# Cross-partition weight maxima moved from Pool all-reduces to PE transposes, DVE reductions and ones-matmuls, with the waits and ordering around them

A Trainium2 kernel in raw Bass, reviewed for correctness before it was run.

## The reference

~~~python
import numpy as np
import jax
import jax.numpy as jnp
def _softmax(x, axis=-1):
    return jax.nn.softmax(x, axis=axis)
def _gelu(x):
    return jax.nn.gelu(x, approximate=True)
def _silu(x):
    return jax.nn.silu(x)
def _sigmoid(x):
    return jax.nn.sigmoid(x)
def _layernorm(x, axis=-1, eps=1e-05):
    m = jnp.mean(x, axis=axis, keepdims=True)
    v = jnp.var(x, axis=axis, keepdims=True)
    return (x - m) / jnp.sqrt(v + eps)
def _scatter_add(tgt, idx, src, axis=0):
    return tgt.at[idx].add(src)
def _segment_sum(src, seg, n):
    return jax.ops.segment_sum(src, seg, n)
kernel_name = 'mk_seq_preln_d1_jaxref_r8_a25073'
def setup_inputs(seed: int=0):
    np.random.seed(seed)
    _w = jnp.asarray
    def _L0_attn_setup():
        import jax, jax.numpy as jnp
        import numpy as np
        N_HEADS = 16
        N_KV_HEADS = 4
        HEAD_DIM = 128
        D_MODEL = 256
        SINK = 4
        WINDOW = 32
        B, T = (2, 256)
        def _sink_window_mask(t: int) -> jnp.ndarray:
            pos = jnp.arange(t)
            q = pos[:, None]
            k = pos[None, :]
            return (k <= q) & ((k < SINK) | (k >= q - WINDOW + 1))
        def _masked_softmax(scores: jnp.ndarray, mask: jnp.ndarray) -> jnp.ndarray:
            floor = jnp.finfo(scores.dtype).min
            ms = jnp.where(mask, scores, floor)
            row_max = jnp.max(ms, axis=-1, keepdims=True)
            row_max = jnp.where(jnp.isfinite(row_max), row_max, jnp.zeros_like(row_max))
            ex = jnp.exp(ms - row_max) * mask.astype(scores.dtype)
            denom = jnp.maximum(jnp.sum(ex, axis=-1, keepdims=True), 1e-09)
            return ex / denom
        key = jax.random.key(seed)
        k0, k1, k2, k3, k4 = jax.random.split(key, 5)
        s = 1.0 / np.sqrt(D_MODEL)
        return {'x': jax.random.normal(k0, (B, T, D_MODEL), dtype=jnp.float32), 'wq': jax.random.normal(k1, (N_HEADS * HEAD_DIM, D_MODEL), dtype=jnp.float32) * s, 'wk': jax.random.normal(k2, (N_KV_HEADS * HEAD_DIM, D_MODEL), dtype=jnp.float32) * s, 'wv': jax.random.normal(k3, (N_KV_HEADS * HEAD_DIM, D_MODEL), dtype=jnp.float32) * s, 'wo': jax.random.normal(k4, (D_MODEL, N_HEADS * HEAD_DIM), dtype=jnp.float32) * s}
    _L0_attn_in = _L0_attn_setup()
    def _L0_ffn_setup():
        import jax, jax.numpy as jnp
        import numpy as np
        QMAX = 127.0
        QMIN = -128.0
        key = jax.random.key(seed)
        k1, k2, k3 = jax.random.split(key, 3)
        B, N, D, O = (4, 512, 256, 256)
        x = jax.random.normal(k1, (B, N, D), dtype=jnp.float32)
        weight = jax.random.normal(k2, (O, D), dtype=jnp.float32)
        bias = jax.random.normal(k3, (O,), dtype=jnp.float32)
        return {'x': x, 'weight': weight, 'bias': bias}
    _L0_ffn_in = _L0_ffn_setup()
    _d = {'L0_attn_x': _L0_attn_in['x'], 'L0_attn_wq': _L0_attn_in['wq'], 'L0_attn_wk': _L0_attn_in['wk'], 'L0_attn_wv': _L0_attn_in['wv'], 'L0_attn_wo': _L0_attn_in['wo'], 'L0_ffn_weight': _L0_ffn_in['weight'], 'L0_ffn_bias': _L0_ffn_in['bias']}
    _x0 = _d['L0_attn_x']
    _d['L0_attn_x'] = jax.random.normal(jax.random.fold_in(jax.random.key(seed), 1), (16, 256, 256), dtype=_x0.dtype)
    del _x0
    return _d
def reference(L0_attn_x, L0_attn_wq, L0_attn_wk, L0_attn_wv, L0_attn_wo, L0_ffn_weight, L0_ffn_bias):
    def _L0_attn_ref(x, wq, wk, wv, wo):
        import jax, jax.numpy as jnp
        import numpy as np
        N_HEADS = 16
        N_KV_HEADS = 4
        HEAD_DIM = 128
        D_MODEL = 256
        SINK = 4
        WINDOW = 32
        B, T = (2, 256)
        def _sink_window_mask(t: int) -> jnp.ndarray:
            pos = jnp.arange(t)
            q = pos[:, None]
            k = pos[None, :]
            return (k <= q) & ((k < SINK) | (k >= q - WINDOW + 1))
        def _masked_softmax(scores: jnp.ndarray, mask: jnp.ndarray) -> jnp.ndarray:
            floor = jnp.finfo(scores.dtype).min
            ms = jnp.where(mask, scores, floor)
            row_max = jnp.max(ms, axis=-1, keepdims=True)
            row_max = jnp.where(jnp.isfinite(row_max), row_max, jnp.zeros_like(row_max))
            ex = jnp.exp(ms - row_max) * mask.astype(scores.dtype)
            denom = jnp.maximum(jnp.sum(ex, axis=-1, keepdims=True), 1e-09)
            return ex / denom
        b, t, _ = x.shape
        group = N_HEADS // N_KV_HEADS
        q = (x @ wq.T).reshape(b, t, N_HEADS, HEAD_DIM).transpose(0, 2, 1, 3)
        k = (x @ wk.T).reshape(b, t, N_KV_HEADS, HEAD_DIM).transpose(0, 2, 1, 3)
        v = (x @ wv.T).reshape(b, t, N_KV_HEADS, HEAD_DIM).transpose(0, 2, 1, 3)
        k_full = jnp.repeat(k, group, axis=1)
        v_full = jnp.repeat(v, group, axis=1)
        scores = jnp.einsum('bhtd,bhsd->bhts', q, k_full) / np.sqrt(HEAD_DIM)
        mask = _sink_window_mask(t)[None, None, :, :]
        attn = _masked_softmax(scores.astype(jnp.float32), mask).astype(x.dtype)
        out = jnp.einsum('bhts,bhsd->bhtd', attn, v_full)
        out = out.transpose(0, 2, 1, 3).reshape(b, t, N_HEADS * HEAD_DIM)
        return out @ wo.T
    def _L0_ffn_ref(x, weight, bias):
        import jax, jax.numpy as jnp
        import numpy as np
        QMAX = 127.0
        QMIN = -128.0
        w_max = jnp.clip(jnp.max(jnp.abs(weight), axis=1, keepdims=True), 1e-08, None)
        w_scale = w_max / QMAX
        w_q = jnp.clip(jnp.round(weight / w_scale), QMIN, QMAX).astype(jnp.int8)
        w_scale = w_scale.squeeze(1).astype(jnp.float32)
        x_max = jnp.max(jnp.abs(x), axis=2, keepdims=True)
        x_scale = jnp.maximum(x_max / QMAX, 1e-12)
        x_q = jnp.clip(jnp.round(x / x_scale), QMIN, QMAX).astype(jnp.int8)
        acc = jnp.einsum('bnd,od->bno', x_q.astype(jnp.int32), w_q.astype(jnp.int32))
        y = acc.astype(jnp.float32) * x_scale.astype(jnp.float32) * w_scale[None, None, :]
        y = y + bias
        return y.astype(x.dtype)
    x = L0_attn_x
    x = x + _L0_attn_ref(_layernorm(x, axis=-1), L0_attn_wq, L0_attn_wk, L0_attn_wv, L0_attn_wo)
    x = x + _L0_ffn_ref(_layernorm(x, axis=-1), L0_ffn_weight, L0_ffn_bias)
    return x
_drawn_inputs = setup_inputs
def setup_inputs(seed=0):
    import zlib
    import numpy as np
    out = dict(_drawn_inputs(seed))
    spreads = {}
    factors = {}
    for name, (base, spread) in spreads.items():
        noise = np.random.default_rng([zlib.crc32(name.encode()), seed]).standard_normal(out[name].shape)
        drawn = base * np.exp(spread * noise) if base else spread * noise
        out[name] = jnp.asarray(drawn.astype(out[name].dtype))
    for name, factor in factors.items():
        out[name] = (out[name] * factor).astype(out[name].dtype)
    return out
~~~

## The kernel before

This version passed the check below.

Parts that the change does not touch are left out, as marked.

~~~python
from contextlib import ExitStack
import concourse.bass as bass
from concourse import mybir
F32 = mybir.dt.float32
F16 = mybir.dt.float16
BF16 = mybir.dt.bfloat16
I32 = mybir.dt.int32
ALU = mybir.AluOpType
ACT = mybir.ActivationFunctionType
AX = mybir.AxisListType
B, T, D = 16, 256, 256
H, KV, HD = 16, 4, 128
NT = 9
STEP, WIN, KEYS = 28, 32, 64
P_UP = 32768.0
MAGIC = 12582912.0
NU = B * KV
GROUPS = [(0, 3), (3, 6), (6, 9)]
CHUNKS = [(0, 5), (5, 9)]
PAIRS = [(0, 0), (0, 1), (1, 0)]
BANK_Q = (0, 1)
BANK_S = (2, 3)
BANK_PT, BANK_KV = 2, 3
BANK_O = (4, 5)
BANK_F = 6
BANK_OUT = 7
KV_TILE = ((0, 0), (1, 0), (1, 1), (0, 1))
# ... lines 28 to 41 left out
WINDOW_COPIES = 2 * len(window_pieces()) + 2
def build(nc, x_d, wq_d, wk_d, wv_d, wo_d, wf_d, bias_d, mask_d, idh_d, idb_d, idf_d, out_d):
    with ExitStack() as ctx:
        def sb(name, shape, dt):
            return ctx.enter_context(nc.sbuf_tensor(name, shape, dt))
        def sem(name):
            return ctx.enter_context(nc.semaphore(name))
        X = sb("X", [128, 2 * B, D], F32)
# ... lines 50 to 58 left out
        idb = sb("idb", [128, 128], BF16)
        idf = sb("idf", [128, 128], F32)
        big = sb("big", [128, KV, 1024], F32)
        pool16 = sb("pool16", [128, 8192], F16)
        wo32 = pool16[:, :].bitcast(F32).rearrange("p (g n) -> p g n", g=KV)
        small = sb("small", [128, 2, 1024], F32)
        amo = sb("amo", [128, KV], F32)
        mag = sb("mag", [128, 1024], BF16)
        wf = sb("wf", [128, 2, D], F32)
        wfr = sb("wfr", [128, 2, D], F32)
        wfi = sb("wfi", [128, 2, D], BF16)
        ones = sb("ones", [128, 128], F32)
        diag = sb("diag", [128, 2, 128], F32)
        am = sb("am", [128, 7], F32)
        amx = sb("amx", [128, 7], F32)
        up = sb("up", [128, 7], F32)
        dn = sb("dn", [128, 7], F32)
        esc = sb("esc", [128, KV], F32)
        nsc = sb("nsc", [128, KV], F32)
        osc = sb("osc", [128, 1], F32)
        ft = sb("ft", [128, 8], F32)
        cst = sb("cst", [128, 4], F32)
        st = sb("st", [128, 2, 2, 6], F32)
        mv = sb("mv", [128, 2, 2, 2], F32)
# ... lines 83 to 90 left out
        VW = [VW0[:, :, :, :],
# ... lines 92 to 98 left out
        E = sb("E", [128, 2, NT, KEYS], F32)
        Pn = small[:, :, 0:NT * KEYS].rearrange("p u (s k) -> p u s k", k=KEYS)
        PP = sb("PP", [128, 2, NT, 2, KEYS], F16)
        PT = sb("PT", [128, 2, 1024], F16)
        OT = pool16[:, 0:4096].rearrange("p (u l h t) -> p u l h t", u=2, l=2, h=4)
# ... lines 104 to 113 left out
        banks = [ctx.enter_context(nc.psum_tensor(f"ps{i}", [128, 512], F32)) for i in range(8)]
        def half(i, dt):
            return banks[i][:, :].bitcast(dt)
        ld_x = [sem(f"ld_x{b}") for b in range(B)]
        ld_q = [sem(f"ld_q{g}") for g in range(KV)]
        ld_o = [sem(f"ld_o{g}") for g in range(KV)]
        ld_k, ld_v, ld_mask = sem("ld_k"), sem("ld_v"), sem("ld_mask")
        ld_idf, ld_idh, ld_idb = sem("ld_idf"), sem("ld_idh"), sem("ld_idb")
        ld_wf, ld_b = sem("ld_wf"), sem("ld_b")
        vw = [sem("vw0"), sem("vw1")]
        out = [sem("out0"), sem("out1")]
        w_ps, wf_ps = sem("w_ps"), sem("wf_ps")
        xt_ps, k_ps, v_ps, q_ps = sem("xt_ps"), sem("k_ps"), sem("v_ps"), sem("q_ps")
        s_ps, pt_ps, o_ps, out_ps = sem("s_ps"), sem("pt_ps"), sem("o_ps"), sem("out_ps")
        ft_ps, fm_ps = sem("ft_ps"), sem("fm_ps")
        peak, w_h, ln_h = sem("peak"), sem("w_h"), sem("ln_h")
        k_h, v_h, q_h, expd = sem("k_h"), sem("v_h"), sem("q_h"), sem("expd")
        p_h, o_h = sem("p_h"), sem("o_h")
        cst_ok, ln_st, ln_xn, xt_ok = sem("cst_ok"), sem("ln_st"), sem("ln_xn"), sem("xt_ok")
        w_s, w_l, w_mo, osc_ok, esc_ok = sem("w_s"), sem("w_l"), sem("w_mo"), sem("osc_ok"), sem("esc_ok")
        k_l, v_l, q_l = sem("k_l"), sem("v_l"), sem("q_l")
        s_m, s_mx, s_nb, p_r = sem("s_m"), sem("s_mx"), sem("s_nb"), sem("p_r")
        pt_ok, o_l, o_h2 = sem("pt_ok"), sem("o_l"), sem("o_h2")
        f_x2, f_st, f_xn, f_s, f_xr, f_xq = (sem("f_x2"), sem("f_st"), sem("f_xn"), sem("f_s"),
                                             sem("f_xr"), sem("f_xq"))
        f_t, f_y, f_z, wf_s, p_dve = sem("f_t"), sem("f_y"), sem("f_z"), sem("wf_s"), sem("p_dve")
        ln_rs, ln_l, w_ar, p_n, p_l = sem("ln_rs"), sem("ln_l"), sem("w_ar"), sem("p_n"), sem("p_l")
        f_rs, f_o, f_xb = sem("f_rs"), sem("f_o"), sem("f_xb")
        W_ORDER = ("k", "v", "q0", "q1", "q2", "q3", "o0", "o1", "o2", "o3")
        L_ORDER = ("k", "q0", "v", "q1", "q2", "q3", "o0", "o1", "o2", "o3")
        def w_at(name, j):
            return 2 * W_ORDER.index(name) + j + 1
        def l_at(name, j=1):
            return 2 * L_ORDER.index(name) + j + 1
        W_BANKS = {"k": (4, 5), "v": (6, 7), "q0": (0, 1), "q1": (4, 5), "q2": (4, 5), "q3": (4, 5),
                   "o0": (6, 1), "o1": (6, 1), "o2": (6, 1), "o3": (6, 1)}
        W_INTO = {"k": (WkT, 0, 4), "v": (WvT, 0, 5), "q0": (WqT, 0, 0), "q1": (WqT, 512, 1),
                  "q2": (WqT, 1024, 2), "q3": (WqT, 1536, 3)}
        def w_halves(name, j):
            if name[0] == "o":
                g = int(name[1])
                hs = slice(4 * g + 2 * j, 4 * g + 2 * j + 2)
                return WoT[:, hs, 0, :], WoT[:, hs, 1, :], 6
            wt, at, c = W_INTO[name]
            r0 = at + 256 * j
            return wt[:, :, 0, r0:r0 + 256], wt[:, :, 1, r0:r0 + 256], c
        def w_bank(name, j):
            return banks[W_BANKS[name][j]][:, :].rearrange("p (k r) -> p k r", k=2)
        S_KV, S_Q0, S_Q, S_O = 4, 8, 12, 16
        x_v = x_d.rearrange("b (t p) d -> b p t d", p=128)
        out_v = out_d.rearrange("b (t p) d -> b p t d", p=128)
        wq_v = wq_d.rearrange("(g t p) d -> g p t d", g=KV, p=128)
        wo_v = wo_d.rearrange("(t p) (g n) -> g p t n", p=128, g=KV)
        b_v = bass.AP(bias_d.tensor, bias_d.offset, [[0, 128], [1, D]])
        def q_views(p, f):
            src = bass.AP(banks[BANK_Q[f]], 0, [[512, 128], [256, 2], [STEP, NT], [1, 32]])
            dst = [bass.AP(Qs, ((p * 2 + l) * NT * 128) + 64 * f, [[4 * NT * 128, 128], [32, 2], [128, NT], [1, 32]])
                   for l in range(2)]
            return src, dst
        def k_views(b, f):
            src = bass.AP(banks[BANK_KV], 0, [[512, 128], [256, 2], [STEP, 8], [1, KEYS - 4]])
            snk = bass.AP(banks[BANK_KV], 0, [[512, 128], [256, 2], [0, 8], [1, 4]])
            return src, snk, [Kw[:, b % 2, 2 * f:2 * f + 2, l] for l in range(2)]
        def v_bank(b, t):
            return {(0, 0): 6, (0, 1): 7, (1, 1): 6}.get((b, t), BANK_KV)
# ... lines 179 to 189 left out
        def _(sp):
            def load_x(b):
                sp.dma_start(X[:, 2 * b:2 * b + 2, :], x_v[b]).then_inc(ld_x[b], 16)
            def v_windows(b):
                p = b % 2
                sp.wait_ge(v_l, 2 * b + 2)
                if b > 1:
                    sp.wait_ge(o_ps, 12 * (b - 1))
                elif b == 1:
                    sp.wait_ge(w_ps, w_at("q3", 1))
                sinks = Vn[0:4, 0, :, :].rearrange("p l n -> p (l n)").unsqueeze(1).to_broadcast([4, 8, 1024])
                sp.dma_start(VW[p][0:4, :, :, :].rearrange("p w l n -> p w (l n)"), sinks).then_inc(vw[p], 16)
# ... lines 202 to 205 left out
            def store(b):
                p = b % 2
                sp.wait_ge(f_o, 2 * b + 2)
                sp.dma_start(out_v[b], yo[:, p]).then_inc(out[p], 16)
            sp.dma_start(idf[:, :], idf_d).then_inc(ld_idf, 16)
            sp.dma_start(idh[:, :], idh_d).then_inc(ld_idh, 16)
            load_x(0)
# ... lines 213 to 216 left out
            for g in range(KV):
                sp.dma_start(big[:, g, :].rearrange("p (t d) -> p t d", d=D), wq_v[g]).then_inc(ld_q[g], 16)
            load_x(1)
            sp.dma_start(mask[:, :, :], mask_d).then_inc(ld_mask, 16)
# ... lines 221 to 241 left out
        def _(pe):
            def w_transpose(name, src, js=(0, 1)):
                for j in js:
                    for n in range(4):
                        if name[0] == "o":
                            piece = src[:, (n % 2) * 512 + (2 * j + n // 2) * 128:(n % 2) * 512 + (2 * j + n // 2) * 128 + 128]
                        else:
                            piece = src[:, (2 * j + n % 2) * D + (n // 2) * 128:(2 * j + n % 2) * D + (n // 2) * 128 + 128]
                        t = pe.transpose(banks[W_BANKS[name][j]][:, n * 128:n * 128 + 128], piece, idf[:, :])
                    t.then_inc(w_ps, 1)
            def wo_transpose(g):
                pe.wait_ge(ld_o[g], 16)
                if g == 1:
                    pe.wait_ge(v_l, 4)
                elif g:
                    pe.wait_ge(w_l, l_at(f"o{g - 1}", 0))
                w_transpose(f"o{g}", wo32[:, g, :], (0,))
                pe.wait_ge(q_l, 2 * (g + 2) + 2)
                w_transpose(f"o{g}", wo32[:, g, :], (1,))
            def x_transpose(b):
                pe.wait_ge(ln_l, b + 1)
                if b == 1:
                    pe.wait_ge(v_l, 1)
                elif b == 2:
                    pe.wait_ge(w_l, l_at("o2", 0))
                elif b == 3:
# ... lines 268 to 295 left out
            def q_fill(u, f):
# ... lines 297 to 307 left out
                for j in range(2):
                    h = 4 * g + 2 * f + j
                    n = 0
                    for k in range(2):
                        for wl, xl in PAIRS:
                            n += 1
                            a = pe.matmul(banks[BANK_Q[f]][:, j * 256:j * 256 + 256], WqT[:, k, wl, h * 128:h * 128 + 128],
                                          xT[:, b % 2, k, xl, :], start=(n == 1), stop=(n == 6))
                a.then_inc(q_ps, 1)
            def scores(u):
                b, g = divmod(u, KV)
                p = u % 2
                pe.wait_ge(q_l, 2 * u + 2)
                if g in (0, 2):
                    pe.wait_ge(k_l, 2 * b + g // 2 + 1)
                for c, (s0, s1) in enumerate(CHUNKS):
                    if c == 0 and u == NU - 1:
                        pe.wait_ge(s_m, 2 * u - 1)
                    elif c == 0 and u > 1:
                        pe.wait_ge(pt_ok, u - 1)
                    if c == 1 and u == 0:
                        pe.wait_ge(k_l, 1)
                    if c == 1 and u > 0:
                        kv_free(u - 1)
                    for s in range(s0, s1):
                        w = max(s - 1, 0)
                        for n, (ql, kl) in enumerate(PAIRS):
                            a = pe.matmul(banks[BANK_S[c]][:, (s - s0) * KEYS:(s - s0 + 1) * KEYS],
                                          Qs[:, p, ql, s * 128:s * 128 + 128], Kw[:, b % 2, g, kl, w, :],
                                          start=(n == 0), stop=(n == 2))
                    a.then_inc(s_ps, 1)
            def kv_free(t):
                if t < 3:
                    pe.wait_ge((k_l, k_l, v_l)[t], (2, 3, 3)[t])
                elif t // KV + 1 < B:
                    kind, n = KV_TILE[t % KV]
                    pe.wait_ge(v_l if kind else k_l, 2 * (t // KV + 1) + n + 1)
                else:
                    pe.wait_ge(s_m, 2 * t + 2)
# ... lines 347 to 363 left out
            def p_transpose(u):
                p = u % 2
                pe.wait_ge(p_l, u + 1) if u < NU - 1 else pe.wait_ge(p_dve, 2)
                if u < NU - 2:
                    pe.wait_ge(s_m, 2 * u + 3 if u < NU - 3 else 2 * NU - 1)
                else:
                    pe.wait_ge(pt_ok, u)
# ... lines 371 to 431 left out
            def ffn_weights():
# ... lines 433 to 435 left out
                for k in range(2):
                    for t in range(2):
                        a = pe.transpose(v[:, k, t * 128:t * 128 + 128], wfi[:, t, k * 128:k * 128 + 128], idb[:, :])
                a.then_inc(wf_ps, 1)
                pe.wait_ge(q_l, 2 * 8 + 1)
                pe.matmul(banks[0][:, 0:256], ones[:, :], diag[:, :, :].rearrange("p t o -> p (t o)"),
                          start=True, stop=True).then_inc(wf_ps, 1)
            pe.wait_ge(ld_idf, 16)
            pe.wait_ge(ld_k, 16)
            w_transpose("k", small[:, 0, :])
            pe.wait_ge(ld_v, 16)
            w_transpose("v", small[:, 1, :])
            pe.wait_ge(ld_idh, 16)
            x_transpose(0)
            pe.wait_ge(ld_q[0], 16)
            w_transpose("q0", big[:, 0, :])
            pe.wait_ge(xt_ok, 1)
            pe.wait_ge(w_l, l_at("k"))
            k_fill(0, 0)
            q_fill(0, 0)
            q_fill(0, 1)
            pe.wait_ge(ld_q[1], 16)
            w_transpose("q1", big[:, 1, :])
            pe.wait_ge(w_l, l_at("v"))
            v_fill(0, 0)
            v_fill(0, 1)
            for t in range(NU - 2):
                b, g = divmod(t, KV)
                back, more = t > 1, b + 1 < B
                last, mm = at(9, t), at(10, t)
                scores(t)
                if more and g == 0:
                    x_transpose(b + 1)
                q_fill(t + 1, 0)
                if back:
                    pv(t - 2, 0)
                    pv(t - 2, 1)
                    pv(t - 2, 2)
                if mm is not None:
                    ffn_mm(mm)
                q_fill(t + 1, 1)
                if t < 2:
                    pe.wait_ge(w_l, l_at(f"q{t + 1}"))
                    pe.wait_ge(ld_q[t + 2], 16)
                    w_transpose(f"q{t + 2}", big[:, t + 2, :])
                if t == 7:
                    ffn_weights()
                if more:
                    kv_fill(t)
                if last is not None:
                    ffn_t(last)
                if t > 0:
                    p_transpose(t - 1)
                if back:
                    if t == 2:
                        pe.wait_ge(v_l, 2)
                    out_proj(t - 2)
                if 1 <= t <= 4:
                    wo_transpose(t - 1)
            u = NU - 2
            scores(u)
            q_fill(u + 1, 0)
            q_fill(u + 1, 1)
            pv(u - 2, 0)
            pv(u - 2, 1)
# ... lines 501 to 525 left out
        def _(act):
            def weight_sum(n, dst, src, loaded):
                act.wait_ge(loaded, 16)
                if n:
                    act.wait_ge(peak, n)
                act.activation(mag[:, :], src, ACT.Abs, accum_out=dst).then_inc(peak, 1)
            def w_high(name):
                for j in range(2):
                    hi, _, c = w_halves(name, j)
                    act.wait_ge(w_ps, w_at(name, j))
                    act.wait_ge(w_s, {4: S_KV, 5: S_KV, 0: S_Q0, 6: S_O}.get(c, S_Q))
                    act.activation(hi, w_bank(name, j), ACT.Copy, scale=up[:, c:c + 1]).then_inc(w_h, 1)
            def ln_split(b):
# ... lines 539 to 547 left out
            def v_high(b, t):
                act.wait_ge(v_ps, 2 * b + t + 1)
                if b and t == 0:
                    act.wait_ge(vw[(b - 1) % 2], 16 * WINDOW_COPIES * ((b - 1) // 2 + 1))
                act.activation(Vn[:, t, 0, :], banks[v_bank(b, t)][:, :], ACT.Copy).then_inc(v_h, 1)
            def q_high(u, f):
                src, dst = q_views(u % 2, f)
                act.wait_ge(q_ps, 2 * u + f + 1)
                act.activation(dst[0], src, ACT.Copy).then_inc(q_h, 1)
            def exps(u, s0, s1):
                p = u % 2
                if s0 == 0:
                    act.wait_ge(s_nb, u + 1)
                    if u > 1:
                        act.wait_ge(p_n, u - 1)
                for s in range(s0, s1):
                    a = act.activation(E[:, p, s, :], Sm[:, s, :], ACT.Exp, bias=nb[:, p, s:s + 1],
# ... lines 565 to 567 left out
            def p_high(u):
                p = u % 2
                if u < NU - 1:
                    act.wait_ge(p_n, u + 1)
                else:
                    act.wait_ge(p_dve, 1)
# ... lines 574 to 576 left out
            def o_high(u, gi):
                src, cols = o_view(u, gi)
                act.wait_ge(o_ps, 3 * u + gi + 1)
                if gi == 0 and u > 1:
                    act.wait_ge(out_ps, u - 1)
                act.activation(OT[:, u % 2, 0, :, cols], src, ACT.Copy, scale=1.0 / P_UP).then_inc(o_h, 1)
            weight_sum(0, am[:, 4:5], small[:, 0, :], ld_k)
            weight_sum(1, am[:, 5:6], small[:, 1, :], ld_v)
            ln_split(0)
            weight_sum(2, am[:, 0:1], big[:, 0, :], ld_q[0])
            w_high("k")
            w_high("v")
            w_high("q0")
            weight_sum(3, am[:, 1:2], big[:, 1, :], ld_q[1])
            k_high(0, 0)
            weight_sum(4, am[:, 2:3], big[:, 2, :], ld_q[2])
            q_high(0, 0)
            weight_sum(5, am[:, 3:4], big[:, 3, :], ld_q[3])
            q_high(0, 1)
            ln_split(1)
            w_high("q1")
            v_high(0, 0)
            v_high(0, 1)
            weight_sum(6, amo[:, 0:1], wo32[:, 0, :], ld_o[0])
            for t in range(NU - 2):
                b, g = divmod(t, KV)
                before, back, more = t > 0, t > 1, b + 1 < B
# ... lines 604 to 660 left out
        def _(dve):
# ... lines 662 to 668 left out
            def ln_norm(b):
                p = b % 2
                dve.wait_ge(ln_rs, 2 * b + 2)
                if b:
                    dve.wait_ge(ln_l, b)
                for t in range(2):
                    dve.tensor_scalar(xn[:, t, :], X[:, 2 * b + t, :], mv[:, p, t, 0:1], rs[:, p, t, 0:1],
                                      ALU.subtract, ALU.mult).then_inc(ln_xn, 1)
            def x_evac(b):
                dve.wait_ge(xt_ps, b + 1)
                dve.tensor_copy(xT[:, b % 2].rearrange("p k l t -> p (k l t)"),
                                half(BANK_KV if b == 0 else BANK_F, F16)).then_inc(xt_ok, 1)
            def k_low(b, f):
                src, snk, dst = k_views(b, f)
# ... lines 683 to 685 left out
            def v_low(b, t):
                dve.wait_ge(v_h, 2 * b + t + 1)
                dve.tensor_tensor(Vn[:, t, 1, :], banks[v_bank(b, t)][:, :], Vn[:, t, 0, :], ALU.subtract).then_inc(v_l, 1)
            def q_low(u, f):
                src, dst = q_views(u % 2, f)
                dve.wait_ge(q_h, 2 * u + f + 1)
                dve.tensor_tensor(dst[1], src, dst[0], ALU.subtract).then_inc(q_l, 1)
            def s_max(u):
# ... lines 694 to 704 left out
                dve.wait_ge(s_m, 2 * u + 2)
                dve.tensor_reduce(mx[:, p, :], Sm[:, :, :], AX.X, ALU.max).then_inc(s_mx, 1)
                dve.wait_ge(s_mx, u + 1)
                if u == 0:
                    dve.wait_ge(esc_ok, 2)
                dve.tensor_scalar(nb[:, p, :], mx[:, p, :], nsc[:, u % KV:u % KV + 1], -3.0e38,
                                  ALU.mult, ALU.max).then_inc(s_nb, 1)
            def probs(u):
                p = u % 2
                dve.wait_ge(expd, u + 1)
                dve.tensor_scalar(sg[:, p, :], sm[:, p, :], 1e-9, 1.0 / P_UP, ALU.max, ALU.mult).then_inc(p_r, 1)
                dve.wait_ge(p_r, 2 * u + 1)
                dve.reciprocal(rr[:, p, :], sg[:, p, :]).then_inc(p_r, 1)
# ... lines 718 to 720 left out
            def o_high(u, gi):
                src, cols = o_view(u, gi)
                dve.wait_ge(o_ps, 3 * u + gi + 1)
                if gi == 0:
                    dve.wait_ge(out_ps, u - 1)
                dve.tensor_scalar(OT[:, u % 2, 0, :, cols], src, 1.0 / P_UP, None, ALU.mult).then_inc(o_h2, 1)
            def o_low(u, gi):
                src, cols = o_view(u, gi)
# ... lines 729 to 732 left out
                dve.scalar_tensor_tensor(OT[:, u % 2, 1, :, cols], src, 1.0 / P_UP, OT[:, u % 2, 0, :, cols],
                                         ALU.mult, ALU.subtract).then_inc(o_l, 1)
            def ffn_residual(b):
                x2 = X[:, 2 * b:2 * b + 2, :]
# ... lines 737 to 739 left out
                dve.scalar_tensor_tensor(x2, banks[BANK_OUT][:, :].rearrange("p (t d) -> p t d", t=2), osc[:, 0:1],
                                         x2, ALU.mult, ALU.add).then_inc(f_x2, 1)
            def ffn_stats(b):
                dve.wait_ge(f_x2, b + 1)
# ... lines 744 to 747 left out
            def ffn_norm(b):
                dve.wait_ge(f_rs, 2 * b + 2)
                for t in range(2):
                    dve.tensor_scalar(xn2[:, t, :], X[:, 2 * b + t, :], mv2[:, t, 0:1], rs2[:, t, 0:1],
                                      ALU.subtract, ALU.mult).then_inc(f_xn, 1)
                dve.wait_ge(f_xn, 2 * b + 2)
                dve.tensor_reduce(fx[:, 0:2], xn2[:, :, :], AX.X, ALU.max, apply_absolute_value=True).then_inc(f_s, 1)
                dve.wait_ge(f_s, 3 * b + 1)
                dve.tensor_scalar(fx[:, 2:4], fx[:, 0:2], 1.0 / 127.0, 1e-12, ALU.mult, ALU.max).then_inc(f_s, 1)
                dve.wait_ge(f_s, 3 * b + 2)
                dve.reciprocal(fx[:, 4:6], fx[:, 2:4]).then_inc(f_s, 1)
            def ffn_quant(b):
                dve.wait_ge(f_s, 3 * b + 3)
                for t in range(2):
                    dve.tensor_scalar(xr[:, t, :], xn2[:, t, :], fx[:, 4 + t:5 + t], MAGIC, ALU.mult, ALU.add).then_inc(f_xr, 1)
                dve.wait_ge(f_xr, 2 * b + 2)
                if b:
                    dve.wait_ge(ft_ps, b)
                dve.tensor_scalar(xq[:, :, :], xr[:, :, :], MAGIC, 127.0, ALU.subtract, ALU.min).then_inc(f_xq, 1)
            def ffn_t_evac(b):
                dve.wait_ge(ft_ps, b + 1)
# ... lines 769 to 771 left out
            def ffn_out(b):
                dve.wait_ge(fm_ps, b + 1)
                if b:
                    dve.wait_ge(f_o, 2 * b - 1)
                for t in range(2):
                    dve.scalar_tensor_tensor(y[:, t, :], banks[BANK_F][:, t * 256:t * 256 + 256], fx[:, 2 + t:3 + t],
                                             wsrow[:, :], ALU.mult, ALU.mult).then_inc(f_y, 1)
                    if b == B - 1:
                        dve.wait_ge(f_y, 2 * b + t + 1)
                        dve.wait_ge(f_xb, 1)
                        dve.tensor_tensor(yo[:, b % 2, t, :], yo[:, b % 2, t, :], y[:, t, :], ALU.add).then_inc(f_z, 1)
            def scales(c0, c1, n, reduced):
                cs = slice(c0, c1)
                dve.wait_ge(w_ar, reduced)
                dve.tensor_scalar(amx[:, cs], amx[:, cs], 1e-30, 1e30, ALU.max, ALU.min).then_inc(w_s, 1)
                dve.wait_ge(w_s, n + 1)
                dve.tensor_scalar(dn[:, cs].bitcast(I32), amx[:, cs].bitcast(I32), 0x7F800000, None,
                                  ALU.bitwise_and).then_inc(w_s, 1)
                dve.wait_ge(w_s, n + 2)
                dve.tensor_scalar(dn[:, cs], dn[:, cs], 1.0 / 2048.0, None, ALU.mult).then_inc(w_s, 1)
                dve.wait_ge(w_s, n + 3)
                dve.reciprocal(up[:, cs], dn[:, cs]).then_inc(w_s, 1)
            def w_low(name):
                for j in range(2):
                    hi, lo, c = w_halves(name, j)
                    dve.wait_ge(w_h, w_at(name, j))
                    dve.scalar_tensor_tensor(lo, w_bank(name, j), up[:, c:c + 1], hi, ALU.mult, ALU.subtract).then_inc(w_l, 1)
            def ffn_weight_scale():
                f = ft
                dve.wait_ge(ld_wf, 16)
                dve.tensor_reduce(f[:, 2:4], wf[:, :, :], AX.X, ALU.max, apply_absolute_value=True).then_inc(wf_s, 1)
                dve.wait_ge(wf_s, 1)
                dve.tensor_scalar(f[:, 2:4], f[:, 2:4], 1e-8, None, ALU.max).then_inc(wf_s, 1)
                dve.wait_ge(wf_s, 2)
                dve.tensor_scalar(f[:, 4:6], f[:, 2:4], 1.0 / 127.0, None, ALU.mult).then_inc(wf_s, 1)
                dve.wait_ge(wf_s, 3)
                dve.scalar_tensor_tensor(f[:, 6:8], f[:, 4:6], -128.0, f[:, 2:4], ALU.mult, ALU.add).then_inc(wf_s, 1)
                dve.wait_ge(wf_s, 4)
                dve.tensor_tensor(f[:, 6:8], f[:, 6:8], f[:, 4:6], ALU.add).then_inc(wf_s, 1)
                dve.wait_ge(wf_s, 5)
                dve.scalar_tensor_tensor(f[:, 4:6], f[:, 6:8], 1.0 / 127.0, f[:, 4:6], ALU.mult, ALU.add).then_inc(wf_s, 1)
                dve.wait_ge(wf_s, 6)
                dve.reciprocal(f[:, 6:8], f[:, 4:6]).then_inc(wf_s, 1)
            def ffn_weight_round():
                f = ft
                dve.wait_ge(wf_s, 7)
                for t in range(2):
                    dve.tensor_scalar(diag[:, t, :], idf[:, :], f[:, 4 + t:5 + t], None, ALU.mult).then_inc(wf_s, 1)
                for t in range(2):
                    dve.tensor_scalar(wfr[:, t, :], wf[:, t, :], f[:, 6 + t:7 + t], MAGIC, ALU.mult, ALU.add).then_inc(wf_s, 1)
                dve.wait_ge(wf_s, 11)
                dve.tensor_scalar(wfi[:, :, :], wfr[:, :, :], MAGIC, 127.0, ALU.subtract, ALU.min).then_inc(wf_s, 1)
            def ffn_weights():
                dve.wait_ge(wf_ps, 1)
                dve.tensor_copy(WfT[:, :, :], half(BANK_F, BF16)[:, 0:512].rearrange("p (k o) -> p k o", k=2)).then_inc(wf_s, 1)
                dve.wait_ge(wf_ps, 2)
                dve.tensor_copy(wsrow[:, :], banks[0][:, 0:256]).then_inc(wf_s, 1)
            dve.memset(cst[:, 0:2], 1e-5).then_inc(cst_ok, 1)
            dve.memset(cst[:, 2:4], -0.5).then_inc(cst_ok, 1)
            dve.memset(ones[:, :], 1.0).then_inc(cst_ok, 1)
            ln_stats(0)
            ln_norm(0)
            scales(4, 6, 0, 1)
            w_low("k")
            scales(0, 1, S_KV, 2)
            x_evac(0)
            w_low("q0")
            w_low("v")
            k_low(0, 0)
            ln_stats(1)
            q_low(0, 0)
            q_low(0, 1)
            ln_norm(1)
            scales(1, 4, S_Q0, 3)
            dve.wait_ge(w_s, S_Q)
            dve.tensor_scalar(esc[:, :], dn[:, 0:4], dn[:, 4:5], 1.0 / (HD ** 0.5), ALU.mult, ALU.mult).then_inc(esc_ok, 1)
            dve.wait_ge(esc_ok, 1)
            dve.tensor_scalar(nsc[:, :], esc[:, :], -1.0, None, ALU.mult).then_inc(esc_ok, 1)
            w_low("q1")
            for t in range(NU - 2):
                b, g = divmod(t, KV)
                before, back, more = t > 0, t > 1, b + 1 < B
                done, norm, quant, last, mm = (at(n, t) for n in (6, 7, 8, 9, 10))
                if before:
                    probs(t - 1)
                s_max(t)
                if t == 0:
                    v_low(0, 0)
                    v_low(0, 1)
                if more and g == 0:
                    x_evac(b + 1)
                if t == 1:
                    dve.wait_ge(peak, 10)
                    dve.tensor_reduce(am[:, 6:7], amo[:, :], AX.X, ALU.max).then_inc(w_mo, 1)
                q_low(t + 1, 0)
                if t == 1:
                    scales(6, 7, S_Q, 4)
                    dve.wait_ge(w_s, S_O)
                    dve.tensor_tensor(osc[:, :], dn[:, 5:6], dn[:, 6:7], ALU.mult).then_inc(osc_ok, 1)
                if done is not None:
                    ffn_residual(done)
                if back:
                    o_low(t - 2, 0)
                    o_low(t - 2, 1)
                    o_low(t - 2, 2)
                q_low(t + 1, 1)
                if t == 0:
                    w_low("q2")
                if t == 1:
                    w_low("q3")
                if done is not None:
                    ffn_stats(done)
                if norm is not None:
# ... lines 885 to 932 left out
            p = (u + 1) % 2
            dve.wait_ge(p_r, 2 * NU)
            dve.wait_ge(p_l, NU - 2)
            dve.tensor_tensor(Pn[:, p], E[:, p], rr[:, p, :].unsqueeze(2).to_broadcast([128, NT, KEYS]),
                              ALU.mult).then_inc(p_dve, 1)
            pt_evac(u)
            dve.wait_ge(p_h, NU)
            dve.tensor_tensor(PP[:, p, :, 1, :], Pn[:, p], PP[:, p, :, 0, :], ALU.subtract).then_inc(p_dve, 1)
            ffn_norm(B - 2)
# ... lines 942 to 949 left out
            ffn_residual(B - 1)
            ffn_stats(B - 1)
            ffn_out(B - 2)
            ffn_norm(B - 1)
            ffn_quant(B - 1)
            ffn_t_evac(B - 1)
            ffn_out(B - 1)
        @block.gpsimd
        def _(pool):
            def all_reduce(c0, c1):
                pool.partition_all_reduce(amx[:, c0:c1], am[:, c0:c1], 128, bass.bass_isa.ReduceOp.max).then_inc(w_ar, 1)
            def ln_rstd(b):
                p = b % 2
                pool.wait_ge(ln_st, 4 * b + 4)
                pool.tensor_tensor(rs[:, p, :, 1], mv[:, p, :, 1], cst[:, 0:2], ALU.add).then_inc(ln_rs, 1)
                pool.wait_ge(ln_rs, 2 * b + 1)
                pool.tensor_tensor(rs[:, p, :, 0], rs[:, p, :, 1], cst[:, 2:4], ALU.pow).then_inc(ln_rs, 1)
            def ln_low(b):
                pool.wait_ge(ln_h, b + 1)
                pool.tensor_tensor(xhl[:, :, 1, :], xn[:, :, :], xhl[:, :, 0, :], ALU.subtract).then_inc(ln_l, 1)
            def f_rstd(b):
                pool.wait_ge(f_st, 4 * b + 4)
                pool.tensor_tensor(rs2[:, :, 1], mv2[:, :, 1], cst[:, 0:2], ALU.add).then_inc(f_rs, 1)
                pool.wait_ge(f_rs, 2 * b + 1)
                pool.tensor_tensor(rs2[:, :, 0], rs2[:, :, 1], cst[:, 2:4], ALU.pow).then_inc(f_rs, 1)
            def p_norm(u):
                p = u % 2
                pool.wait_ge(p_r, 2 * u + 2)
                if u > 1:
                    pool.wait_ge(p_l, u - 1)
                pool.tensor_tensor(Pn[:, p], E[:, p], rr[:, p, :].unsqueeze(2).to_broadcast([128, NT, KEYS]),
                                   ALU.mult).then_inc(p_n, 1)
            def p_low(u):
                p = u % 2
                pool.wait_ge(p_h, u + 1)
                pool.tensor_tensor(PP[:, p, :, 1, :], Pn[:, p], PP[:, p, :, 0, :], ALU.subtract).then_inc(p_l, 1)
            def add_bias(b, to):
                pool.wait_ge(ld_b, 16)
                if b > 1:
                    pool.wait_ge(out[b % 2], 16 * (b // 2))
                return pool.tensor_tensor(yo[:, b % 2], to, brow[:, :].unsqueeze(1).to_broadcast([128, 2, D]), ALU.add)
            def ffn_store(b):
                pool.wait_ge(f_y, 2 * b + 2)
                add_bias(b, y[:, :, :]).then_inc(f_o, 1)
                pool.wait_ge(f_o, 2 * b + 1)
                pool.tensor_tensor(yo[:, b % 2], yo[:, b % 2], X[:, 2 * b:2 * b + 2, :], ALU.add).then_inc(f_o, 1)
            pool.wait_ge(cst_ok, 3)
            ln_rstd(0)
            pool.wait_ge(peak, 2)
            all_reduce(4, 6)
            ln_low(0)
            pool.wait_ge(peak, 3)
            all_reduce(0, 1)
            pool.wait_ge(peak, 6)
            all_reduce(1, 4)
            ln_rstd(1)
            ln_low(1)
            for t in range(NU - 2):
                b, g = divmod(t, KV)
                done, kept = at(6, t), at(11, t)
                if t:
                    p_norm(t - 1)
                if t == 1:
                    pool.wait_ge(w_mo, 1)
                    all_reduce(6, 7)
                if t:
                    p_low(t - 1)
                if kept is not None:
                    ffn_store(kept)
                if t == 3 or (g == 2 and t > 2 and b + 2 < B):
                    ln_low(b + 2)
                if done is not None:
                    f_rstd(done)
                if g == 0 and b + 2 < B:
                    ln_rstd(b + 2)
            p_norm(NU - 3)
            p_low(NU - 3)
            ffn_store(B - 3)
            f_rstd(B - 2)
# ... lines 1029 to 1045 left out
_INS = ["L0_attn_x", "L0_attn_wq", "L0_attn_wk", "L0_attn_wv", "L0_attn_wo", "L0_ffn_weight", "L0_ffn_bias"]
def kernel(**inputs):
# ... lines 1048 to 1057 left out
    for name, a, dt in given:
        arrays[f"in_{name}"] = a
        args.append(nc.dram_tensor(f"in_{name}", a.shape, dt, kind="ExternalInput").ap())
    args.append(nc.dram_tensor("out_0", (B, T, D), F32, kind="ExternalOutput").ap())
# ... lines 1062 to 1065 left out
~~~

## The change

The per-partition weight sums in `am` must become one maximum per column, known on all 128 partitions, before the power-of-two weight scales can be formed. The change takes the four slow `partition_all_reduce` calls off Pool. PE transposes the columns of a set into a PSUM bank that is idle at that point, DVE takes the maxima and puts them on a small diagonal `dg`, and a ones-matmul sends them back to every partition. Two new semaphores, `am_ps` and `am_s`, carry the hand-offs, and two ACT weight sums move earlier so that the "q" set is ready in time.

~~~diff
--- before.py
+++ after.py
@@ -69,8 +69,10 @@
         wfi = sb("wfi", [128, 2, D], BF16)
         ones = sb("ones", [128, 128], F32)
         diag = sb("diag", [128, 2, 128], F32)
         am = sb("am", [128, 7], F32)
+        top = sb("top", [128, 1], F32)
+        dg = sb("dg", [128, 4], F32)
         amx = sb("amx", [128, 7], F32)
         up = sb("up", [128, 7], F32)
         dn = sb("dn", [128, 7], F32)
         esc = sb("esc", [128, KV], F32)
@@ -121,24 +123,25 @@
         ld_idf, ld_idh, ld_idb = sem("ld_idf"), sem("ld_idh"), sem("ld_idb")
         ld_wf, ld_b = sem("ld_wf"), sem("ld_b")
         vw = [sem("vw0"), sem("vw1")]
         out = [sem("out0"), sem("out1")]
-        w_ps, wf_ps = sem("w_ps"), sem("wf_ps")
+        w_ps, wf_ps, am_ps = sem("w_ps"), sem("wf_ps"), sem("am_ps")
         xt_ps, k_ps, v_ps, q_ps = sem("xt_ps"), sem("k_ps"), sem("v_ps"), sem("q_ps")
         s_ps, pt_ps, o_ps, out_ps = sem("s_ps"), sem("pt_ps"), sem("o_ps"), sem("out_ps")
         ft_ps, fm_ps = sem("ft_ps"), sem("fm_ps")
         peak, w_h, ln_h = sem("peak"), sem("w_h"), sem("ln_h")
         k_h, v_h, q_h, expd = sem("k_h"), sem("v_h"), sem("q_h"), sem("expd")
         p_h, o_h = sem("p_h"), sem("o_h")
         cst_ok, ln_st, ln_xn, xt_ok = sem("cst_ok"), sem("ln_st"), sem("ln_xn"), sem("xt_ok")
+        am_s = sem("am_s")
         w_s, w_l, w_mo, osc_ok, esc_ok = sem("w_s"), sem("w_l"), sem("w_mo"), sem("osc_ok"), sem("esc_ok")
         k_l, v_l, q_l = sem("k_l"), sem("v_l"), sem("q_l")
         s_m, s_mx, s_nb, p_r = sem("s_m"), sem("s_mx"), sem("s_nb"), sem("p_r")
         pt_ok, o_l, o_h2 = sem("pt_ok"), sem("o_l"), sem("o_h2")
         f_x2, f_st, f_xn, f_s, f_xr, f_xq = (sem("f_x2"), sem("f_st"), sem("f_xn"), sem("f_s"),
                                              sem("f_xr"), sem("f_xq"))
         f_t, f_y, f_z, wf_s, p_dve = sem("f_t"), sem("f_y"), sem("f_z"), sem("wf_s"), sem("p_dve")
-        ln_rs, ln_l, w_ar, p_n, p_l = sem("ln_rs"), sem("ln_l"), sem("w_ar"), sem("p_n"), sem("p_l")
+        ln_rs, ln_l, p_n, p_l = sem("ln_rs"), sem("ln_l"), sem("p_n"), sem("p_l")
         f_rs, f_o, f_xb = sem("f_rs"), sem("f_o"), sem("f_xb")
         W_ORDER = ("k", "v", "q0", "q1", "q2", "q3", "o0", "o1", "o2", "o3")
         L_ORDER = ("k", "q0", "v", "q1", "q2", "q3", "o0", "o1", "o2", "o3")
         def w_at(name, j):
@@ -158,8 +161,11 @@
             r0 = at + 256 * j
             return wt[:, :, 0, r0:r0 + 256], wt[:, :, 1, r0:r0 + 256], c
         def w_bank(name, j):
             return banks[W_BANKS[name][j]][:, :].rearrange("p (k r) -> p k r", k=2)
+        SETS = {"kv": (0, 4, 6, 2), "q0": (1, 0, 1, 3), "q": (2, 1, 4, 6), "o": (3, 6, 7, None)}
+        def am_bank(name):
+            return banks[BANK_OUT if name == "o" else BANK_S[0]]
         S_KV, S_Q0, S_Q, S_O = 4, 8, 12, 16
         x_v = x_d.rearrange("b (t p) d -> b p t d", p=128)
         out_v = out_d.rearrange("b (t p) d -> b p t d", p=128)
         wq_v = wq_d.rearrange("(g t p) d -> g p t d", g=KV, p=128)
@@ -248,8 +254,20 @@
                         else:
                             piece = src[:, (2 * j + n % 2) * D + (n // 2) * 128:(2 * j + n % 2) * D + (n // 2) * 128 + 128]
                         t = pe.transpose(banks[W_BANKS[name][j]][:, n * 128:n * 128 + 128], piece, idf[:, :])
                     t.then_inc(w_ps, 1)
+            def columns_up(name):
+                n, c0, c1, summed = SETS[name]
+                if summed:
+                    pe.wait_ge(peak, summed)
+                else:
+                    pe.wait_ge(w_mo, 1)
+                pe.transpose(am_bank(name)[0:c1 - c0, 0:128], am[:, c0:c1], idf[:, :]).then_inc(am_ps, 1)
+            def maxima_out(name):
+                n, c0, c1, _ = SETS[name]
+                m = c1 - c0
+                pe.wait_ge(am_s, 2 * n + 2)
+                pe.matmul(am_bank(name)[:, 128:128 + m], ones[0:m, :], dg[0:m, 0:m], start=True, stop=True).then_inc(am_ps, 1)
             def wo_transpose(g):
                 pe.wait_ge(ld_o[g], 16)
                 if g == 1:
                     pe.wait_ge(v_l, 4)
@@ -320,9 +338,11 @@
                 pe.wait_ge(q_l, 2 * u + 2)
                 if g in (0, 2):
                     pe.wait_ge(k_l, 2 * b + g // 2 + 1)
                 for c, (s0, s1) in enumerate(CHUNKS):
-                    if c == 0 and u == NU - 1:
+                    if c == 0 and u == 0:
+                        pe.wait_ge(w_s, S_Q)
+                    elif c == 0 and u == NU - 1:
                         pe.wait_ge(s_m, 2 * u - 1)
                     elif c == 0 and u > 1:
                         pe.wait_ge(pt_ok, u - 1)
                     if c == 1 and u == 0:
@@ -444,17 +464,23 @@
             pe.wait_ge(ld_k, 16)
             w_transpose("k", small[:, 0, :])
             pe.wait_ge(ld_v, 16)
             w_transpose("v", small[:, 1, :])
+            columns_up("kv")
             pe.wait_ge(ld_idh, 16)
             x_transpose(0)
+            maxima_out("kv")
             pe.wait_ge(ld_q[0], 16)
             w_transpose("q0", big[:, 0, :])
+            columns_up("q0")
+            maxima_out("q0")
             pe.wait_ge(xt_ok, 1)
             pe.wait_ge(w_l, l_at("k"))
             k_fill(0, 0)
             q_fill(0, 0)
+            columns_up("q")
             q_fill(0, 1)
+            maxima_out("q")
             pe.wait_ge(ld_q[1], 16)
             w_transpose("q1", big[:, 1, :])
             pe.wait_ge(w_l, l_at("v"))
             v_fill(0, 0)
@@ -465,15 +491,20 @@
                 last, mm = at(9, t), at(10, t)
                 scores(t)
                 if more and g == 0:
                     x_transpose(b + 1)
+                if t == 1:
+                    pe.wait_ge(v_l, 2)
+                    columns_up("o")
                 q_fill(t + 1, 0)
                 if back:
                     pv(t - 2, 0)
                     pv(t - 2, 1)
                     pv(t - 2, 2)
                 if mm is not None:
                     ffn_mm(mm)
+                if t == 1:
+                    maxima_out("o")
                 q_fill(t + 1, 1)
                 if t < 2:
                     pe.wait_ge(w_l, l_at(f"q{t + 1}"))
                     pe.wait_ge(ld_q[t + 2], 16)
@@ -487,9 +518,9 @@
                 if t > 0:
                     p_transpose(t - 1)
                 if back:
                     if t == 2:
-                        pe.wait_ge(v_l, 2)
+                        pe.wait_ge(w_s, S_O)
                     out_proj(t - 2)
                 if 1 <= t <= 4:
                     wo_transpose(t - 1)
             u = NU - 2
@@ -587,12 +618,12 @@
             w_high("k")
             w_high("v")
             w_high("q0")
             weight_sum(3, am[:, 1:2], big[:, 1, :], ld_q[1])
+            weight_sum(4, am[:, 2:3], big[:, 2, :], ld_q[2])
+            weight_sum(5, am[:, 3:4], big[:, 3, :], ld_q[3])
             k_high(0, 0)
-            weight_sum(4, am[:, 2:3], big[:, 2, :], ld_q[2])
             q_high(0, 0)
-            weight_sum(5, am[:, 3:4], big[:, 3, :], ld_q[3])
             q_high(0, 1)
             ln_split(1)
             w_high("q1")
             v_high(0, 0)
@@ -779,12 +810,20 @@
                     if b == B - 1:
                         dve.wait_ge(f_y, 2 * b + t + 1)
                         dve.wait_ge(f_xb, 1)
                         dve.tensor_tensor(yo[:, b % 2, t, :], yo[:, b % 2, t, :], y[:, t, :], ALU.add).then_inc(f_z, 1)
-            def scales(c0, c1, n, reduced):
-                cs = slice(c0, c1)
-                dve.wait_ge(w_ar, reduced)
-                dve.tensor_scalar(amx[:, cs], amx[:, cs], 1e-30, 1e30, ALU.max, ALU.min).then_inc(w_s, 1)
+            def maxima(name):
+                n, c0, c1, _ = SETS[name]
+                m = c1 - c0
+                dve.wait_ge(am_ps, 2 * n + 1)
+                dve.tensor_reduce(top[0:m, :], am_bank(name)[0:m, 0:128], AX.X, ALU.max).then_inc(am_s, 1)
+                dve.wait_ge(am_s, 2 * n + 1)
+                dve.tensor_scalar(dg[0:m, 0:m], idf[0:m, 0:m], top[0:m, 0:1], None, ALU.mult).then_inc(am_s, 1)
+            def scales(name):
+                i, c0, c1, _ = SETS[name]
+                n, cs = 4 * i, slice(c0, c1)
+                dve.wait_ge(am_ps, 2 * i + 2)
+                dve.tensor_scalar(amx[:, cs], am_bank(name)[:, 128:128 + c1 - c0], 1e-30, 1e30, ALU.max, ALU.min).then_inc(w_s, 1)
                 dve.wait_ge(w_s, n + 1)
                 dve.tensor_scalar(dn[:, cs].bitcast(I32), amx[:, cs].bitcast(I32), 0x7F800000, None,
                                   ALU.bitwise_and).then_inc(w_s, 1)
                 dve.wait_ge(w_s, n + 2)
@@ -830,20 +869,24 @@
             dve.memset(cst[:, 2:4], -0.5).then_inc(cst_ok, 1)
             dve.memset(ones[:, :], 1.0).then_inc(cst_ok, 1)
             ln_stats(0)
             ln_norm(0)
-            scales(4, 6, 0, 1)
+            dve.wait_ge(ld_idf, 16)
+            maxima("kv")
+            scales("kv")
             w_low("k")
-            scales(0, 1, S_KV, 2)
+            maxima("q0")
+            scales("q0")
             x_evac(0)
             w_low("q0")
             w_low("v")
             k_low(0, 0)
             ln_stats(1)
+            maxima("q")
             q_low(0, 0)
             q_low(0, 1)
             ln_norm(1)
-            scales(1, 4, S_Q0, 3)
+            scales("q")
             dve.wait_ge(w_s, S_Q)
             dve.tensor_scalar(esc[:, :], dn[:, 0:4], dn[:, 4:5], 1.0 / (HD ** 0.5), ALU.mult, ALU.mult).then_inc(esc_ok, 1)
             dve.wait_ge(esc_ok, 1)
             dve.tensor_scalar(nsc[:, :], esc[:, :], -1.0, None, ALU.mult).then_inc(esc_ok, 1)
@@ -862,11 +905,12 @@
                     x_evac(b + 1)
                 if t == 1:
                     dve.wait_ge(peak, 10)
                     dve.tensor_reduce(am[:, 6:7], amo[:, :], AX.X, ALU.max).then_inc(w_mo, 1)
+                    maxima("o")
                 q_low(t + 1, 0)
                 if t == 1:
-                    scales(6, 7, S_Q, 4)
+                    scales("o")
                     dve.wait_ge(w_s, S_O)
                     dve.tensor_tensor(osc[:, :], dn[:, 5:6], dn[:, 6:7], ALU.mult).then_inc(osc_ok, 1)
                 if done is not None:
                     ffn_residual(done)
@@ -955,10 +999,8 @@
             ffn_t_evac(B - 1)
             ffn_out(B - 1)
         @block.gpsimd
         def _(pool):
-            def all_reduce(c0, c1):
-                pool.partition_all_reduce(amx[:, c0:c1], am[:, c0:c1], 128, bass.bass_isa.ReduceOp.max).then_inc(w_ar, 1)
             def ln_rstd(b):
                 p = b % 2
                 pool.wait_ge(ln_st, 4 * b + 4)
                 pool.tensor_tensor(rs[:, p, :, 1], mv[:, p, :, 1], cst[:, 0:2], ALU.add).then_inc(ln_rs, 1)
@@ -994,25 +1036,16 @@
                 pool.wait_ge(f_o, 2 * b + 1)
                 pool.tensor_tensor(yo[:, b % 2], yo[:, b % 2], X[:, 2 * b:2 * b + 2, :], ALU.add).then_inc(f_o, 1)
             pool.wait_ge(cst_ok, 3)
             ln_rstd(0)
-            pool.wait_ge(peak, 2)
-            all_reduce(4, 6)
             ln_low(0)
-            pool.wait_ge(peak, 3)
-            all_reduce(0, 1)
-            pool.wait_ge(peak, 6)
-            all_reduce(1, 4)
             ln_rstd(1)
             ln_low(1)
             for t in range(NU - 2):
                 b, g = divmod(t, KV)
                 done, kept = at(6, t), at(11, t)
                 if t:
                     p_norm(t - 1)
-                if t == 1:
-                    pool.wait_ge(w_mo, 1)
-                    all_reduce(6, 7)
                 if t:
                     p_low(t - 1)
                 if kept is not None:
                     ffn_store(kept)
~~~

## The check

The check is the build for the chip, then a run in the instruction-level simulator with its race detector on. The run must end, and the outputs must be finite and agree with the reference within bounds. The ways it can end:

A. it passes
B. a data race: two accesses to the same memory (SBUF, PSUM or DRAM) that nothing orders, a PSUM bank conflict among them
C. a semaphore race: a wait that different increments can meet, or an increment or clear that is not ordered with a wait and can change what the wait sees
D. deadlock or hang: instructions wait on each other for ever, whether the build finds the cycle, the simulator stops, or the run times out
E. NaN or inf turns up in an output or on the way
F. wrong values: finite, but they differ from the reference by more than the check allows
G. a read of memory that was never written or still holds another tile's data, or an access out of bounds
H. the build refuses the kernel: no space, an operand or instruction that the hardware rules do not allow, or a check of the builder such as low-precision accumulation
I. the chip stops the program with an error

## The review, before the run

**Semaphore counts.** PE increments `am_ps` once per `columns_up` and once per `maxima_out`, in the order kv 1/2, q0 3/4, q 5/6, o 7/8. DVE waits `2*n+1` and `2*n+2`, which matches. DVE increments `am_s` twice per set, and PE waits `2*n+2` = 2, 4, 6, 8. `w_s` still rises by four per set, so `S_KV`…`S_O` = 4, 8, 12, 16 hold. Each of these semaphores has one producing engine, so no wait can be met by a foreign increment.

**Deadlock, prologue.** `columns_up("kv")` needs `peak` 2, which ACT reaches before `ln_split(0)`. `maxima_out("kv")` follows `x_transpose(0)`, which needs ACT and Pool work that does not depend on the scales. `columns_up("q")` needs `peak` 6. Sums 3 to 5 now follow `w_high("q0")`, which needs `w_s` 8, and that needs only `am_ps` 4. No cycle.

**Deadlock, t == 1.** PE waits `w_mo` before `q_fill(2, 0)`. DVE sets it after `probs(0)`, `s_max(1)` and `peak` 10. This is safe if ACT's sums 7 to 9 come before `q_high(2, 0)`. Those lines are not shown; DVE already waited there before `q_low(2, 0)`, so early sums are likely.

**SBUF hand-offs.**
- `ones`: its memset reaches PE through `cst_ok` 3, Pool's `ln_rs`, DVE's `ln_norm(0)` and then `am_s`.
- `idf`: PE and DVE both wait `ld_idf`.
- `dg`: it is rewritten only after `scales` of the previous set has waited for the matmul that read it.
- `top`: DVE waits `am_s` between writing and reading it.
- `Pn` over `small`: Pool no longer waits `peak`, but `p_norm(0)` follows `expd` through DVE, later than the sums.

**Bank 7, set "o".** `pe.wait_ge(v_l, 2)` frees it from V tile 1. `pe.wait_ge(w_s, S_O)` holds `out_proj(0)` until `scales("o")` has read it. Safe.

**Bank 2, sets kv, q0, q.**
- Transposes use columns 0:128 and broadcast maxima use 128 onward, so the bytes are disjoint.
- `scores(0)` waits `w_s` 12, after the last DVE read. Safe.
- `columns_up("q")` comes after PE's wait on `xt_ok`, and `x_evac(0)` follows `scales("q0")` on DVE. Ordered.
- `maxima_out("q0")` waits `am_s` 4, which DVE gives after `scales("kv")`. Ordered.
- `columns_up("q0")` is different. After `maxima_out("kv")` raises `am_ps` to 2, DVE runs `tensor_scalar(amx[:, cs], am_bank(name)[:, 128:128 + c1 - c0], ...)`, reading bank 2 on all partitions and raising `w_s` to 1. PE goes on with `ld_q[0]`, eight transposes into banks 0 and 1, `peak` 3, and then the transpose into `am_bank(name)[0:1, 0:128]`, also bank 2.
- PE has seen only `am_s` 2, which precedes that DVE read. `ld_q[0]` comes from a DMA and `peak` 3 from ACT's third sum, and neither depends on `w_s`. Nothing orders this PE write against the DVE read.

The columns differ, but bank and quadrant 0 are shared. The Trainium skill's page on PSUM says that a TensorE write and a VectorE access to one bank and quadrant collide even at disjoint columns, and tells authors to guard by bank. In time the eight transposes probably separate the two. A checker that looks only at bytes or at simulated overlap would stay quiet; one that asks for an ordering per bank would not.

**Shapes and numerics.** The transpose takes [128, m] to [m, 128]. `ones[0:m, :]` against `dg[0:m, 0:m]` gives each column maximum on all 128 partitions. Off-diagonal products are zero and all operands are written. Only the exponent bits are used afterwards. SBUF grows by 20 bytes per partition before padding, and there is one more semaphore.

The least trusted place is `columns_up("q0")` against the bank 2 read in `scales("kv")`.

A 0.34, B 0.53, C 0.01, D 0.06, E 0.01, F 0.01, G 0.01, H 0.02, I 0.01

Forecast: B

## The result

The version failed with a data race.

~~~text
PsumBankConflict: PSUM bank conflict (core 0): DVE READ(ps2) and the earlier PE WRITE(ps2) both use PSUM bank 2, partitions 0-31, and nothing orders them: the earlier instruction is PE instruction #35 and engine DVE is only synchronized with PE instructions through #26. Two engines may not access one 2048-byte PSUM bank within the same 32-partition quadrant at the same time, reads included and whether or not their bytes overlap (here partitions 0-0 on PE and 0-127 on DVE): the bank is one single-ported RAM per partition and the hardware does not arbitrate. On trn2 the NEFF runs to completion and NRT reports TRAINIUM_NC_ERROR_TYPE_PSUM_COLLISION (NRT_EXEC_COMPLETED_WITH_ERR, code 1004), a colliding read can return corrupted data and a colliding Activation or DVE write is mostly dropped; measured for every pairing of a PE write, an Activation read or write and a DVE read or write in one block, clean across quadrants and across banks. Order the two with a semaphore wait, or put them on different banks. (neuron-cc's scheduler fences such pairs, in a pass concourse does not run; Tile serializes the accesses to each PSUM bank.)
Prior Instruction I-548 :  PE Matmult wait:S[peak]>=3 out=[dt.float32@ps2_set:[[512, 1], [1, 128]]] in=[dt.float32@idf_set:[[128, 128], [1, 128]], dt.float32@am_set:[[7, 128], [1, 1]]] start_tensor_calc=True stop_tensor_calc=True is_transpose=True tile_size=(128, 32) tile_position=(0, 0)  update:S[am_ps]++1
Current Instruction I-10930 : DVE TensorScalarPtr wait:S[am_ps]>=2 out=[dt.float32@amx_set+4:[[7, 128], [1, 2]]] in=[dt.float32@ps2_set+128:[[512, 128], [1, 2]], 0.000000000000000000000000000001, 1000000000000000000000000000000] op0=AluOpType.max reverse0=False op1=AluOpType.min reverse1=False apply_transpose=False is_tensor_scalar_addr=False is_scalar_tensor_tensor=False is_tensor_tensor_scan=False negate_second_output=False  update:S[w_s]++1
~~~

## The repair

A later version passed the same check. Against the failing version:

~~~diff
--- before.py
+++ after.py
@@ -251,18 +251,20 @@
                     for n in range(4):
                         if name[0] == "o":
                             piece = src[:, (n % 2) * 512 + (2 * j + n // 2) * 128:(n % 2) * 512 + (2 * j + n // 2) * 128 + 128]
                         else:
                             piece = src[:, (2 * j + n % 2) * D + (n // 2) * 128:(2 * j + n % 2) * D + (n // 2) * 128 + 128]
                         t = pe.transpose(banks[W_BANKS[name][j]][:, n * 128:n * 128 + 128], piece, idf[:, :])
                     t.then_inc(w_ps, 1)
             def columns_up(name):
                 n, c0, c1, summed = SETS[name]
+                if name in ("q0", "q"):
+                    pe.wait_ge(w_s, 4 * n - 3)
                 if summed:
                     pe.wait_ge(peak, summed)
                 else:
                     pe.wait_ge(w_mo, 1)
                 pe.transpose(am_bank(name)[0:c1 - c0, 0:128], am[:, c0:c1], idf[:, :]).then_inc(am_ps, 1)
             def maxima_out(name):
                 n, c0, c1, _ = SETS[name]
                 m = c1 - c0
                 pe.wait_ge(am_s, 2 * n + 2)
~~~

## Why

**The fault.** Sets kv, q0 and q share PSUM bank 2, because `am_bank` returns `banks[BANK_S[0]]` for every name but "o", and `BANK_S = (2, 3)`. Each set uses the bank four times. PE transposes into columns 0:128, DVE reduces them, PE writes the broadcast from column 128 on, and DVE reads that broadcast in `scales`. The hand-offs inside a set are all guarded. Between kv and q0 one is missing: PE may start q0's transpose before DVE has finished its last read for kv.

The message identifies both instructions:
- The DVE one waits `am_ps` >= 2, reads `ps2_set+128` and writes two columns at `amx_set+4`. That is the first `tensor_scalar` of `scales("kv")`, since kv covers columns 4 and 5.
- The PE one waits `peak` >= 3 and transposes one column of `am`. That is `columns_up("q0")`, with c0 = 0, c1 = 1 and `summed` = 3.

The PE numbers agree with the program order. Weights k and v take 16 transposes, and `columns_up("kv")` is #17. If the omitted body of `x_transpose(0)` issues eight, which fits the 1024 half-precision columns that `x_evac` copies, `maxima_out("kv")` is #26. Eight more transposes of q0 make `columns_up("q0")` #35. DVE, having waited for `am_ps` 2, is synchronized through #26 and no further.

The other direction is open as well. Up to #35, the latest DVE progress that PE has waited for on this path is `am_s` 2, in `maxima_out("kv")`. That comes before the read, which raises `w_s` to 1. `ld_q[0]` is a DMA and `peak` 3 is an ACT sum, and neither depends on the read. Once `ld_q[0]` and `peak` 3 had come and the eight q0 transposes were issued, PE was therefore free to write bank 2 without waiting for that read.

The columns are disjoint, but both instructions use partition 0. The checker works per bank and 32-partition quadrant, so this is a conflict.

**The repair.** `pe.wait_ge(w_s, 4 * n - 3)` sits at the head of `columns_up` for q0 and q. For q0, n is 1 and the wait is `w_s` >= 1, the increment attached to the very read in `scales("kv")`. The transpose can no longer start before that read is complete. This is a real ordering, not a way round the check.

It adds no cycle. The read in `scales("kv")` waits for `am_ps` 2, which `maxima_out("kv")` gives earlier on PE, and the DVE work before it is already behind `am_s` 2. The later run ended and passed.

For q the same line waits `w_s` >= 5, the read in `scales("q0")`. By the printed code that order already held. PE waits `xt_ok` 1 before `columns_up("q")`, and on DVE `x_evac(0)` comes after `scales("q0")`, which itself waits for `w_s` 5 and beyond. This half looks redundant; a repair with q0 alone is not run. Sets kv and "o" are left as they were.

**Not settled.** The message calls the PE write the earlier one, but it does not show whether the two overlapped in simulated time. Because the check stopped at this conflict, the failing run says nothing about later places. The passing run covers them only with the new wait in.

## On a chip

It can do harm if the two accesses meet in time: the Trainium skill's page on PSUM says that a TensorE write and a VectorE read on one bank and quadrant raise a collision error even at disjoint columns, with status 1004 and possibly wrong data in the read. Here that data would be k and v maxima in the quadrant of partitions 0-31, from which the scales are made; which of those partitions would suffer is not shown. Whether they would actually overlap on a chip is not shown.

## The review in hindsight

The review was right, on the exact pair the tool named. The deciding step was to ask what DVE progress PE had seen before `columns_up("q0")`: "PE has seen only `am_s` 2, which precedes that DVE read." It then ruled out `ld_q[0]` and `peak` 3 as substitutes, and refused to let disjoint columns close the case, because bank and quadrant were shared.

It also cleared `columns_up("q")` through `xt_ok` and `x_evac(0)`, which the printed code supports.

One aside is weak: "In time the eight transposes probably separate the two." That assumed DVE would read before PE came round, with no count of DVE's lag. The message lists the PE write as the earlier instruction. That guess, with the doubt about what the checker looks at, left 0.34 on a pass, more than the missing edge deserved.

## What to carry to other kernels

When several rounds of a hand-off share one PSUM bank, check the edge from the last reader of one round back to the first writer of the next, not only the edges inside a round. Disjoint columns do not excuse it: the checker, and by the Trainium skill's page on PSUM the hardware, count bank and 32-partition quadrant. A wait on a DMA or on a third engine that has not itself waited for the read does not stand in for a wait on the reader's own completion, and work placed in between is time, not order.
